# A change to a kernel

A Trainium2 kernel in raw Bass. Each change is traced through the code before it is run; then its result is given, and at the end why.

## The inputs

From the reference program:

~~~python
kernel_name = 'mk_gnn_preln_d2_gnn_r8_d3d61d'
~~~

The reference program's inputs, by name, type and shape:

~~~text
x: float32 [1250, 1024]
src: int32 [20000]
dst: int32 [20000]
edge_weight: float32 [20000]
L0_gnn_wenc: float32 [500, 1024]
L0_gnn_benc: float32 [500]
L0_gnn_wdec: float32 [1024, 500]
L0_gnn_bdec: float32 [1024]
L0_gnn_conv_weight: float32 [500, 500]
L0_gnn_lin_weight: float32 [500, 500]
L1_gnn_W: float32 [1024, 1024]
L1_gnn_b: float32 [1024]
~~~

## The kernel

This version passes the check below. Parts that the changes do not touch are left out, as marked.

~~~python
from contextlib import ExitStack
import concourse.bass as bass
from concourse import mybir
ALU = mybir.AluOpType
ACT = mybir.ActivationFunctionType
AX = mybir.AxisListType.X
F32 = mybir.dt.float32
F32R = mybir.dt.float32r
F16 = mybir.dt.float16
BF16 = mybir.dt.bfloat16
I32 = mybir.dt.int32
U32 = mybir.dt.uint32
NODES, D, F, EDGES = 1250, 1024, 500, 20000
P = 128
T = 10
KD = D // P
KF = 4
FP = KF * P
B = 2 * P
NB = 5
S = 500
NS = 3
W = 25
NW = NODES // W
WS = S // W
WC = W * T
SUB = 5
SD = W // SUB
KC = SD * T
ROWS = NODES // SD
EP = 125
RG = ROWS // EP
ALIGN = 8
ROW = 128
HC = EDGES // ALIGN // EP
CH = EDGES // EP
RING = 3
UNITS = 4
STG = 4
XBANKS = 6
LATE = 2
XRING = 4
WPARTS = 3
LAG = 3
SIGS = 4
FIRST = 6
ZRING = 9
AHEAD = 2
HSCALE = 1024.0
MAGIC = 12582912.0
EPS = 1e-5
KEY, SLO, W1, W2, W3 = range(5)
QS = ((0, 4), (4, 8), (8, 10))
W1_LOADS = 4
W1_CUTS = {(0, 0): (0, 1, 2, 3, 4), (0, 1): (5,), (0, 2): (6,), (0, 3): (7,)}
def tile_rows(t):
    return min(P, NODES - P * t)
def feat_rows(f):
    return min(P, F - P * f)
def block_cols(b):
    return min(B, NODES - B * b)
def agg_cols(n):
    return min(S, NODES - S * n)
def schedule():
    def turn(b):
        return [("t", b, q) for q in range(KD // 2)]
    def statistics(a, b):
        return [("stats", t) for t in range(a, b)] + [("roots", a, b)]
    def norms(b):
        return [("norm", 2 * b), ("norm", 2 * b + 1)]
    def encoder(b):
        return [("e", b, f) for f in range(KF)]
    def mix(*lists):
        return [s for _, _, s in sorted(((j + 0.5) / len(l), i, s) for i, l in enumerate(lists) for j, s in enumerate(l))]
    cut_we = [("cut", "we", k) for k in range(KD)]
    cut_wc = [("cut", "wc", k) for k in range(KF)]
    cut_wl = [("cut", "wl", k) for k in range(KF)]
    steps = statistics(0, 2) + norms(0) + turn(0) + [("lo", *s) for s in turn(0)] + cut_we + statistics(2, 4)
    dense = encoder(0)[:2] + norms(1) + [("edges",)] + turn(1) + encoder(0)[2:] + statistics(4, 6) + norms(2) + turn(2)
    dense += mix(encoder(1), statistics(6, 8) + norms(3)) + turn(3) + mix(encoder(2), statistics(8, 10) + norms(4)) + turn(4)
    dense += [("load", "wc")] + encoder(3) + cut_wc + encoder(4) + [("load", "wl")]
    dense += [("g", t) for t in range(5)] + mix(cut_wl, [("g", t) for t in range(5, T)])
    cost = {"t": 0.8, "e": 2.5, "g": 2.6}
    stream = [(0, ("hot", 0)), (0, ("hot", 1))]
    for w in range(NW):
        stream += [(w, ("win", w))]
        if w == WS + STG:
            stream += [(w, ("raw", 0))]
        if w + 2 < NW:
            stream += [(w, ("hot", w + 2))]
    begin = dense.index(("t", 1, KD // 2 - 1)) + 1
    total, spent, late = sum(cost.get(s[0], 0.0) for s in dense[begin:]), 0.0, []
    for i, s in enumerate(dense + [("end",)]):
        while stream and i >= begin and (stream[0][0] * total <= spent * NW or s[0] == "end"):
# ... lines 95 to 107 left out
            steps += [("lo", *late.pop(0))]
    steps += [("lo", *g) for g in late]
    turned = [("c", t, q) for t in range(T) for q in range(len(QS))]
    steps += [("swl", 0), ("general",)]
    for n in range(NS):
        if n:
            steps += [("swl", n)]
        units = [("unit", n, k) for k in range(T)]
        steps += units[:AHEAD]
        for k in range(T):
# ... lines 118 to 131 left out
        steps += [("s", n)]
    assert not turned
    for t in range(T):
        steps += [("p", t), ("stats1", t), ("roots1", t, t + 1), ("norm1", t)]
        if t:
            steps += [("h1lo", t - 1)]
    steps += [("h1lo", T - 1), ("load", "w1")]
# ... lines 139 to 147 left out
def build(nc, x, edge_rows, heads_dst, nat_src, nat_dst, nat_w,
          wenc, benc, wdec, wconv, wlin, w1, b1, out):
    adj = nc.dram_tensor("adj_scratch", (P, NW, WC), F32).ap()
    rest = nc.dram_tensor("rest_scratch", (P, T, NODES), F16).ap()
    STEPS = schedule()
    banks_of, before_in_bank, accs, his, last, turns = {}, {}, {}, {}, {}, {}
    def bank_for(g, first, n):
        i = turns.get((first, n), 0)
        turns[first, n] = i + 1
        banks_of[g] = first + i % n
        before_in_bank[g] = last.get(banks_of[g])
        last[banks_of[g]] = g
    dense = (0, XBANKS)
    for s in STEPS:
        if s[0] == "p":
            dense = (0, 8)
        if s[0] == "swl":
            for f in range(KF):
                bank_for(("s", s[1], f), *dense)
        elif s[0] == "c":
            bank_for(s, XBANKS, 8 - XBANKS)
        elif s[0] in ("t", "e", "g", "z", "bias", "edges"):
            bank_for(s, *dense)
        elif s[0] in ("p", "o"):
# ... lines 172 to 180 left out
    with ExitStack() as ctx:
        base = (nc.sbuf_base + 31) // 32 * 32
        def at(name, shape, dt, off):
            n = 1
            for s in shape[1:]:
                n *= s
            assert base + off + n * (2 if dt in (F16, BF16) else 4) <= nc.sbuf_usable_end, name
            return nc.alloc_sbuf_tensor_at(name, shape, dt, offset=base + off)
        def sem(name):
            return ctx.enter_context(nc.semaphore(name))
        top = [0]
        def small(name, shape, dt):
            n = 1
            for s in shape[1:]:
                n *= s
            off = top[0]
            top[0] += (n * (2 if dt in (F16, BF16) else 4) + 31) // 32 * 32
            return at(name, shape, dt, off)
        kkey = small("kkey", [128, ROWS, 2], BF16)
        skey = small("skey", [128, ROWS, 2], BF16)
        wq = small("wq", [128, ROWS, WPARTS, 2], BF16)
# ... lines 202 to 212 left out
        benc_c = small("benc_c", [P, KF], F32)
        stats = small("stats", [P, 2, 2, 6], F32)
        mv = small("mv", [P, T, 2], F32)
        std = small("std", [P, T], F32)
        rstd = small("rstd", [P, T], F32)
        nbias = small("nbias", [P, T], F32)
        deg = small("deg", [P, T], F32)
        dsq = small("dsq", [P, T], F32)
        dis = small("dis", [P, T], F32)
        dis_s = small("dis_s", [P, T], F32)
        dis_u = small("dis_u", [P, T], F32)
        dis16 = small("dis16", [P, T, 2], F16)
        csum = small("csum", [P, T], F32)
        cb = small("cb", [P, T], F32)
        epsc = small("epsc", [P, 1], F32)
        wbase = small("wbase", [EP, RG], F32)
        start_f = small("start_f", [EP, RG], F32)
        start = small("start", [EP, RG], U32)
# ... lines 231 to 233 left out
        R_HT = (top[0] + 31) // 32 * 32
        R_C = R_HT + 40000
        R_H0T = R_HT + 65536 + 4 * B * ZRING
        R_STG = R_H0T + 32768
        R_RAW = R_STG + 4000 + SIGS * B * 4
        R_G = R_RAW + 20000
        R_OX = R_G + 40960
        R_X = R_OX + (RING * SUB * (256 + 8 * KC) + 31) // 32 * 32
        R_END = R_X + XRING * 4096
        assert R_C + 32768 <= R_H0T and base + R_END <= nc.sbuf_usable_end, (base + R_END, nc.sbuf_usable_end)
        hT = [at(f"hT{i}", [P, KF, NODES], F32R, R_HT + 20000 * i) for i in range(2)]
        cnt = at("cnt", [P, T, NODES], F16, R_C)
# ... lines 246 to 248 left out
        o_src = at("o_src", [128, RING, SUB, 128], BF16, R_OX)
        o_key = at("o_key", [128, RING, SUB, 1 + WPARTS, KC], BF16, R_OX + RING * SUB * 256)
        we = [at(f"we{i}", [P, KD, F], F32R, R_G + 16000 * i) for i in range(2)]
        h0 = at("h0", [P, XRING, D], F32, R_X)
        edges = at("edges", [EP, RG, 3, ROW], I32, R_RAW)
        er = [at(f"er{i}", [EP, RG, ROW], F32, R_RAW + 3072 + 1024 * i) for i in range(5)]
        fld = at("fld", [EP, 5, RG, ROW], BF16, R_RAW + 3072 + 1024 * 5)
# ... lines 256 to 258 left out
        before = at("before", [EP, HC, ROWS], F16, R_C)
        wc = [at(f"wc{i}", [P, KF, F], F32R, R_X + 8000 * i) for i in range(2)]
        g_ = [at(f"g{i}", [P, T, F], F32R, R_G + 20000 * i) for i in range(2)]
        wl = [at(f"wl{i}", [P, KF, F], F32R, R_H0T + 8000 * i) for i in range(2)]
# ... lines 263 to 272 left out
        wd = [at("wd_hi", [P, KF, D], F32R, R_C + 16384), at("wd_lo", [P, KF, D], F32R, R_C)]
# ... lines 274 to 282 left out
        cut_of = {
            "we": (at("we_raw", [P, KD, F], F32, R_G + 16000), we),
            "wc": (at("wc_raw", [P, KF, F], F32, R_X + 8000), wc),
            "wl": (at("wl_raw", [P, KF, F], F32, R_H0T + 8000), wl),
            "wd": (at("wd_raw", [P, KF, D], F32, R_C), wd),
            "w1": (at("w1_raw", [P, KD, D], F32, R_HT + 32768), w1s),
        }
        bank = [ctx.enter_context(nc.psum_tensor(f"bank{i}", [128, 512], F32)) for i in range(8)]
        wbank = bank[XBANKS:]
# ... lines 292 to 294 left out
        benc_in = sem("benc_in")
        b1_in = sem("b1_in")
        x_in = [sem(f"x_in{t}") for t in range(T)]
        cut_in = {n: sem(f"{n}_in") for n in ("we", "wc", "wl", "wd")}
        w1_in = [sem(f"w1_in{i}") for i in range(W1_LOADS)]
        raw_in = [sem(f"raw_in{n}") for n in range(NS)]
        raw_again = sem("raw_again")
# ... lines 302 to 304 left out
        iotas = sem("iotas")
# ... lines 306 to 310 left out
        fields_turned = sem("fields_turned")
        cols_ready = sem("cols_ready")
        cap_acc = sem("cap_acc")
        missed_ready = sem("missed_ready")
        key_ready = sem("key_ready")
        pair_ready = sem("pair_ready")
# ... lines 317 to 319 left out
        bias_rows = sem("bias_rows")
# ... lines 321 to 325 left out
        cut_ready = {n: sem(f"{n}_ready") for n in ("we", "wc", "wl", "wd", "w1")}
        sig_ready = sem("sig_ready")
        mv_ready = sem("mv_ready")
        std_ready = sem("std_ready")
        deg_parts = sem("deg_parts")
        deg_sums = sem("deg_sums")
        dsq_ready = sem("dsq_ready")
        rstd_ready = sem("rstd_ready")
        relu_ready = sem("relu_ready")
        wl_used = sem("wl_used")
# ... lines 336 to 353 left out
        block = ctx.enter_context(nc.Block())
        def acc_done(eng, g):
            eng.wait_ge(acc_ready, accs[g] + 1)
        def hi_done(eng, g):
            eng.wait_ge(hi_ready, his[g] + 1)
        def read_done(eng, g):
            eng.wait_ge(bank_free, accs[g] + 1)
        def cut_done(eng, name, k):
            eng.wait_ge(cut_ready[name], k + 1)
        roots = {(i, t): n + 1 for n, (i, t0, t1) in enumerate(
            [(int(s[0] == "roots1"), *s[1:]) for s in STEPS if s[0] in ("roots", "roots1")]) for t in range(t0, t1)}
        def cut_lo(eng, ops, s):
            raw_w, parts = cut_of[s[1]]
            eng.wait_ge(cut_hi, cuts[s] + 1)
            ops.tensor_tensor(parts[1][:, s[2], :], raw_w[:, s[2], :], parts[0][:, s[2], :].bitcast(F32),
                              ALU.subtract).then_inc(cut_ready[s[1]], 1)
        def loaded(eng, name, k):
            eng.wait_ge(w1_in[k * W1_LOADS // KD] if name == "w1" else cut_in[name], 16)
        def z_free(eng, b, k):
            i = b * KD + k - ZRING
            if i >= 0:
                acc_done(eng, ("o", 2 * (i // KD) + 1, 1))
        @block.sync
        def _(sp):
            def rows(a, t):
                return a[P * t:P * t + tile_rows(t), :]
            def load_raw(n, done):
                sp.dma_start(raw[:, 0:agg_cols(n) // W, :, :].rearrange("p w s d -> p w (s d)"),
                             adj[:, WS * n:WS * n + agg_cols(n) // W, :]).then_inc(done, 16)
            sp.dma_start(heads_i[:], heads_dst).then_inc(heads_in, 16)
            for t in range(XRING):
                sp.dma_start(h0[0:tile_rows(t), t, :], rows(x, t)).then_inc(x_in[t], 16)
                if t == 1:
                    sp.dma_start(cut_of["we"][0][:], wenc.rearrange("(k p) f -> p k f", p=P)).then_inc(cut_in["we"], 16)
                    sp.dma_start(benc_c[:], benc).then_inc(benc_in, 16)
            for s in STEPS:
                if s[0] == "win":
                    w = s[1]
# ... lines 392 to 407 left out
                elif s[0] == "t" and s[2] == KD // 2 - 1:
                    acc_done(sp, s)
                    for t in range(2 * s[1] + XRING, min(2 * s[1] + XRING + 2, T)):
                        sp.dma_start(h0[0:tile_rows(t), t % XRING, :], rows(x, t)).then_inc(x_in[t], 16)
                elif s == ("load", "wc"):
                    acc_done(sp, ("t", NB - 1, KD // 2 - 1))
                    sp.dma_start(cut_of["wc"][0][:], wconv.rearrange("(k p) f -> p k f", p=P)).then_inc(cut_in["wc"], 16)
                elif s == ("load", "wl"):
                    acc_done(sp, ("e", NB - 1, KF - 1))
                    sp.dma_start(cut_of["wl"][0][:], wlin.rearrange("(k p) f -> p k f", p=P)).then_inc(cut_in["wl"], 16)
                elif s == ("load", "w1"):
                    acc_done(sp, ("p", T - 1, 1))
# ... lines 420 to 472 left out
        def _(pool):
            def iota(o, pattern, first, step):
                nc.gpsimd.iota(o, pattern, base=first, channel_multiplier=step,
                               allow_small_or_imprecise_dtypes=True).then_inc(iotas, 1)
            iota(lane[:], [[1, 128]], 0, 0)
            iota(pcol[:], [[0, 1]], 0, 1)
            iota(firsts[:], [[SD, ROWS]], 0, 0)
            iota(wbase[:], [[-SD * EP, RG]], 0, -SD)
            iota(iota_s[:], [[1, 128]], 0, 0)
            iota(iota_k[:], [[1, WC]], 1, 0)
            nc.gpsimd.memset(epsc[:], EPS).then_inc(iotas, 1)
            nc.gpsimd.memset(ones[:], 1.0).then_inc(iotas, 1)
            nc.gpsimd.memset(ones16[:], 1.0).then_inc(iotas, 1)
            pool.wait_ge(starts_ready, 1)
            for j in range(RG):
                nc.gpsimd.indirect_dma_start(edges[:, j, :, :].rearrange("p f e -> p (f e)"), None, edge_rows,
                                             bass.IndirectOffsetOnAxis(ap=start[:, j:j + 1], axis=0)).then_inc(rows_in, 16)
            pool.wait_ge(iotas, 9)
            for s in STEPS:
                if s[0] == "edges":
                    nc.gpsimd.memset(hT[0][96:128, KF - 1, :].bitcast(F32), 1.0).then_inc(bias_rows, 1)
                    nc.gpsimd.memset(hT[1][96:128, KF - 1, :].bitcast(F32), 0.0).then_inc(bias_rows, 1)
                elif s[0] == "general":
                    pool.wait_ge(missed_ready, 1)
                    m = pool.value_load(missed[0:1, 0:1], min_val=0, max_val=1)
                    with pool.If(m != 0):
                        pool.wait_ge(stage_ready, NW)
                        nc.gpsimd.memset(dacc[:], 0.0).then_inc(gen_deg, 1)
                        with pool.Fori(0, NW) as w:
                            pool.wait_ge(gen_deg, w + 1)
                            pool.wait_ge(gen_stage, 3 * w + 3)
                            nc.gpsimd.tensor_tensor(dacc[:], dacc[:], stage[:, 1, :], ALU.add).then_inc(gen_deg, 1)
                        pool.wait_ge(gen_deg, NW + 1)
                    pool.wait_ge(stage_ready, NW)
                elif s[0] == "o":
                    t = s[1]
                    n = tile_rows(t)
                    pool.wait_ge(bt_ready, t + 1)
                    pool.wait_ge(h1_ready, T)
                    nc.gpsimd.tensor_tensor(x1[t][0:n, :], x1[t][0:n, :], bt[0:n, :], ALU.add).then_inc(xo_ready, 1)
        @block.scalar
        def _(act):
            for s in STEPS:
                if s[0] == "norm":
                    t = s[1]
                    n = tile_rows(t)
                    act.wait_ge(rstd_ready, t + 1)
                    nc.scalar.activation(h0[0:n, t % XRING, :], h0[0:n, t % XRING, :], ACT.Relu, bias=nbias[0:n, t:t + 1],
                                         scale=rstd[0:n, t:t + 1]).then_inc(relu_ready, 1)
                elif s[0] in ("roots", "roots1"):
                    t0, t1 = s[1:]
                    act.wait_ge(iotas, 9)
                    act.wait_ge(mv_ready, T * (s[0] == "roots1") + t1)
                    n = tile_rows(t1 - 1)
                    if n < P and t1 - t0 > 1:
                        nc.scalar.activation(std[:, t0:t1 - 1], mv[:, t0:t1 - 1, 1], ACT.Sqrt, bias=epsc[:])
                        t0 = t1 - 1
                    nc.scalar.activation(std[0:n, t0:t1], mv[0:n, t0:t1, 1], ACT.Sqrt, bias=epsc[0:n, :]).then_inc(std_ready, 1)
                elif s[0] == "degrees":
                    act.wait_ge(deg_sums, 1)
                    nc.scalar.activation(dsq[:], deg[:], ACT.Sqrt).then_inc(dsq_ready, 1)
                elif s[0] == "cut":
                    raw_w, parts = cut_of[s[1]]
                    loaded(act, s[1], s[2])
                    if s[1:] == ("w1", 0):
                        act.wait_ge(h1_ready, T)
                    nc.scalar.copy(parts[0][:, s[2], :], raw_w[:, s[2], :]).then_inc(cut_hi, 1)
                elif s[0] == "t":
                    b, q = s[1:]
# ... lines 542 to 547 left out
                elif s[0] == "e":
# ... lines 549 to 554 left out
                    if b == 0:
                        act.wait_ge(bias_rows, 2)
                    nc.scalar.activation(hT[0][0:m, f, B * b:B * b + n], bank[banks_of[s]][0:m, 0:n], ACT.Sigmoid,
                                         bias=benc_c[0:m, f:f + 1])
                    nc.scalar.activation(sig[0:m, i, 0:n], bank[banks_of[s]][0:m, 0:n], ACT.Sigmoid,
                                         bias=benc_c[0:m, f:f + 1]).then_inc(sig_ready, 1)
                elif s[0] == "g":
                    t = s[1]
                    n = tile_rows(t)
                    acc_done(act, s)
                    nc.scalar.copy(g_[0][0:n, t, :], bank[banks_of[s]][0:n, 0:F]).then_inc(hi_ready, 1)
                elif s[0] == "edges":
                    act.wait_ge(fields_turned, 1)
                    for i in range(2):
                        ins = nc.scalar.copy(wq[:, :, i, :], wbank[1][:, ROWS * i:ROWS * (i + 1)].unsqueeze(2).broadcast_to([128, ROWS, 2]))
                    ins.then_inc(cols_ready, 1)
                elif s[0] == "win":
                    w = s[1]
                    act.wait_ge(pair_used, w + 1)
                    o = wbank[w % 2][:, 0:2 * WC].rearrange("p (i c s d) -> p c i s d", i=SUB, c=2, s=T)
                    nc.scalar.copy(cnt[:, :, W * w:W * w + W].rearrange("p s (i d) -> p i s d", i=SUB), o[:, 0]).then_inc(cnt_ready, 1)
                    if w >= STG:
                        act.wait_ge(stage_out[w % STG], 16 * (w // STG))
                    nc.scalar.copy(stage[:, w % STG, :].rearrange("p (s i d) -> p i s d", s=T, i=SUB), o[:, 1]).then_inc(stage_ready, 1)
                elif s[0] == "general":
                    act.wait_ge(missed_ready, 1)
# ... lines 581 to 613 left out
                elif s[0] == "s":
                    n = s[1]
                    c = agg_cols(n)
                    for f in range(KF):
                        g = ("s", n, f)
                        acc_done(act, g)
                        nc.scalar.copy(st[0][0:feat_rows(f), f, S * n:S * n + c], bank[banks_of[g]][0:feat_rows(f), 0:c]).then_inc(hi_ready, 1)
                elif s[0] == "norm1":
                    t = s[1]
                    n = tile_rows(t)
                    act.wait_ge(rstd_ready, T + t + 1)
                    nc.scalar.activation(h1[0][0:n, t, :], x1[t][0:n, :], ACT.Relu, bias=nbias[0:n, t:t + 1],
                                         scale=rstd[0:n, t:t + 1]).then_inc(h1_hi_ready, 1)
                    if t >= 2:
                        act.wait_ge(h1_ready, t - 1)
                    nc.scalar.activation(relu1[0:n, t % 2, :], x1[t][0:n, :], ACT.Relu, bias=nbias[0:n, t:t + 1],
                                         scale=rstd[0:n, t:t + 1]).then_inc(relu_ready, 1)
                elif s[0] == "z":
                    b, k = s[1:]
# ... lines 633 to 644 left out
        def _(dve):
            chain = [0]
            v = nc.vector
            def link(ins):
                chain[0] += 1
                ins.then_inc(vec, 1)
                dve.wait_ge(vec, chain[0])
            def divide(o, tmp, a, n):
                link(v.tensor_scalar(tmp, a, 1.0 / n, -(n - 1) / (2.0 * n), ALU.mult, ALU.add))
                link(v.tensor_scalar(o, tmp, MAGIC, MAGIC, ALU.add, ALU.subtract))
            def statistics(t, src, n, rows):
                for i in range(2):
                    if n > 1 and i == 0:
                        dve.wait_ge(mv_ready, n - 1)
                    ins = v.bn_stats(stats[0:rows, t % 2, i, :], src[:, 512 * i:512 * (i + 1)])
                link(ins)
                v.bn_aggr(mv[0:rows, t, :], stats[0:rows, t % 2, :, :].rearrange("p a b -> p (a b)")).then_inc(mv_ready, 1)
            def norm(t, scaled):
                n = tile_rows(t)
                dve.wait_ge(mv_ready, T * scaled + t + 1)
                dve.wait_ge(std_ready, roots[scaled, t])
                r, m = rstd[0:n, t:t + 1], nbias[0:n, t:t + 1]
                link(v.reciprocal(r, std[0:n, t:t + 1]))
                if scaled:
                    link(v.tensor_tensor(r, r, dis_s[0:n, t:t + 1], ALU.mult))
                v.scalar_tensor_tensor(m, mv[0:n, t, 0:1], -1.0, r, ALU.mult, ALU.mult).then_inc(rstd_ready, 1)
            dve.wait_ge(iotas, 9)
            v.tensor_scalar(ident16[:], lane[:], pcol[:], None, ALU.is_equal)
            v.tensor_scalar(identb[:], lane[:], pcol[:], None, ALU.is_equal)
            v.tensor_scalar(ident[:], lane[:], pcol[:], None, ALU.is_equal).then_inc(idents, 1)
            dve.wait_ge(idents, 1)
            dve.wait_ge(heads_in, 16)
            link(v.tensor_copy(heads[:], heads_i[:]))
            for c in range(HC):
                ins = v.tensor_scalar(before[:, c, :], firsts[:], heads[:, c:c + 1], None, ALU.is_gt)
            ins.then_inc(before_ready, 1)
            dve.wait_ge(starts_acc, 1)
            link(v.tensor_scalar(start_f[:], wbank[1][0:EP, 2 * ROWS + 2:2 * ROWS + 2 + RG], -1.0, 0.0, ALU.add, ALU.max))
            v.tensor_copy(start[:], start_f[:]).then_inc(starts_ready, 1)
            for s in STEPS:
                if s[0] == "stats":
                    t = s[1]
                    n = tile_rows(t)
                    dve.wait_ge(x_in[t], 16)
                    statistics(t, h0[0:n, t % XRING, :], t, n)
                elif s[0] == "norm":
                    norm(s[1], 0)
                elif s[0] == "cut":
                    cut_lo(dve, v, s)
                elif s[0] == "edges":
                    dve.wait_ge(rows_in, 16 * RG)
                    wt = edges[:, :, 2, :].bitcast(F32)
                    sf, df, a, b, r = [e[:] for e in er]
# ... lines 698 to 711 left out
                    link(v.scalar_tensor_tensor(a, b, float(SD), df, ALU.mult, ALU.add))
                    v.scalar_tensor_tensor(f[KEY], a, 1.0, sf, ALU.add, ALU.mult).then_inc(fields_ready, 1)
                elif s == ("lo", "edges"):
                    s = s[1:]
                    acc_done(dve, s)
                    v.tensor_copy(wq[:, :, 2, :], bank[banks_of[s]][:, 0:ROWS].unsqueeze(2).broadcast_to([128, ROWS, 2])).then_inc(bank_free, 1)
                    dve.wait_ge(cap_acc, 1)
                    for i, o in enumerate((kkey, skey)):
                        ins = v.tensor_copy(o[:], wbank[0][:, ROWS * i:ROWS * (i + 1)].unsqueeze(2).broadcast_to([128, ROWS, 2]))
                    ins.then_inc(cols_ready, 1)
                    v.tensor_scalar(missed[:], wbank[0][0:1, 2 * ROWS:2 * ROWS + 1], float(EDGES), None, ALU.is_lt).then_inc(missed_ready, 1)
                    dve.wait_ge(cols_ready, 2)
                elif s[0] == "hot":
                    w = s[1]
                    if w >= RING:
# ... lines 727 to 734 left out
                    v.tensor_tensor(o_src[:, r, :, :].rearrange("p w (c i) -> p w c i", i=2), lanes,
                                    skey[:, ws, :].unsqueeze(2).broadcast_to([128, SUB, 64, 2]), ALU.is_equal)
                    dve.wait_ge(key_ready, w + 1)
                    for i in range(WPARTS):
                        ins = v.tensor_tensor(o_key[:, r, :, 1 + i, :].rearrange("p w (c i) -> p w c i", i=2), key,
                                              wq[:, ws, i, :].unsqueeze(2).broadcast_to([128, SUB, KC // 2, 2]), ALU.mult)
                    ins.then_inc(pair_ready, 1)
                elif s[:2] == ("lo", "t"):
                    s = s[1:]
                    b, q = s[1:]
# ... lines 745 to 769 left out
                        def glink(ins):
                            n[0] += 1
                            ins.then_inc(gen_fields, 1)
                            dve.wait_ge(gen_fields, n[0])
# ... lines 774 to 787 left out
                        def keyed(m_, rel, hi_, width):
                            v.tensor_scalar(a, rel, 0.0, None, ALU.is_ge).then_inc(gen_fields, 1)
                            dve.wait_ge(gen_fields, m_ + 1)
                            v.scalar_tensor_tensor(a, rel, float(width), a, ALU.is_lt, ALU.mult).then_inc(gen_fields, 1)
                            dve.wait_ge(gen_fields, m_ + 2)
                            v.scalar_tensor_tensor(d_, hi_, float(width), rel, ALU.mult, ALU.add).then_inc(gen_fields, 1)
                            dve.wait_ge(gen_fields, m_ + 3)
                            v.scalar_tensor_tensor(key, d_, 1.0, a, ALU.add, ALU.mult).then_inc(gen_fields, 1)
# ... lines 796 to 879 left out
                elif s[0] == "p":
# ... lines 881 to 883 left out
                    for i in range(2):
                        g = ("p", t, i)
                        half = slice(512 * i, 512 * (i + 1))
                        acc_done(dve, g)
                        v.tensor_tensor(x1[t][0:n, half], bank[banks_of[g]][0:n, :], x1[t][0:n, half], ALU.add).then_inc(bank_free, 1)
                elif s[0] == "stats1":
                    t = s[1]
                    read_done(dve, ("p", t, 1))
                    statistics(t, x1[t][0:tile_rows(t), :], T + t, tile_rows(t))
                elif s[0] == "norm1":
                    norm(s[1], 1)
                elif s[0] == "h1lo":
                    t = s[1]
                    n = tile_rows(t)
# ... lines 898 to 900 left out
                elif s[0] == "bias":
                    acc_done(dve, s)
                    pc = bank[banks_of[s]][:, 0:2 * T].rearrange("p (t i) -> p t i", i=2)
                    v.tensor_reduce(csum[:], pc, AX, ALU.add).then_inc(bank_free, 1)
                    read_done(dve, s)
                    v.tensor_tensor(cb[:], csum[:], dis_u[:], ALU.mult).then_inc(cb_ready, 1)
# ... lines 907 to 924 left out
        def _(pe):
            def take(g):
                if before_in_bank[g] is not None:
                    read_done(pe, before_in_bank[g])
                elif banks_of[g] >= XBANKS:
                    pe.wait_ge(stage_ready, NW)
                return bank[banks_of[g]]
            def product(o, lhs, rhs, first, last):
                pe.matmul(o, lhs[0], rhs[0], start=first, stop=False, skip_group_check=True)
                pe.matmul(o, lhs[0], rhs[1], start=False, stop=False, skip_group_check=True)
                return pe.matmul(o, lhs[1], rhs[0], start=False, stop=last, skip_group_check=True)
# ... lines 936 to 1006 left out
            for s in STEPS:
# ... lines 1008 to 1032 left out
                elif s[0] == "t":
# ... lines 1034 to 1036 left out
                    for i in range(2):
                        for j in range(2):
                            k, t = 2 * q + i, 2 * b + j
                            n = tile_rows(t)
                            ins = pe.transpose(o[:, B * i + P * j:B * i + P * j + n], h0[0:n, t % XRING, 128 * k:128 * (k + 1)],
                                               ident[0:n, 0:n])
                    ins.then_inc(acc_ready, 1)
                elif s[0] == "e":
# ... lines 1045 to 1068 left out
                        def pair(k, first):
                            pe.wait_ge(gen_pair, k + 1)
                            key, o = gen_key[:], wbank[0]
                            pe.matmul(o[:, 0:WC], gen_src[0][:], key, start=first, stop=False, skip_group_check=True)
                            for part in gen_src[1:]:
                                ins = pe.matmul(o[:, WC:2 * WC], part[:], key, start=False, stop=False, skip_group_check=True)
                            ins.then_inc(gen_used, 1)
                        def counted(k, first):
                            pe.wait_ge(gen_pair, k + NW * CH + 1)
                            pe.matmul(wbank[0][:, 0:WC], gen_src[0][:], gen_key[:], start=first, stop=False,
                                      skip_group_check=True).then_inc(gen_used, 1)
# ... lines 1080 to 1090 left out
                        pe.wait_ge(gen_rest, 2 * NW)
                    pe.wait_ge(missed_ready, 1)
                elif s[0] == "swl":
                    n = s[1]
                    c = agg_cols(n)
                    for f in range(KF):
                        m = feat_rows(f)
                        o = take(("s", n, f))[0:m, 0:c]
                        for k in range(KF):
                            cut_done(pe, "wl", k)
                            r = feat_rows(k)
                            ins = product(o, [wl[i][0:r, k, P * f:P * f + m] for i in range(2)],
                                          [hT[i][0:r, k, S * n:S * n + c] for i in range(2)], k == 0, False)
                    ins.then_inc(wl_used, 1)
                elif s[0] == "sk":
                    n, k = s[1:]
                    u = n * T + k
# ... lines 1108 to 1151 left out
def kernel(**inputs):
# ... lines 1153 to 1156 left out
    def rows(v, pad):
        v = np.concatenate([v, np.full(ROW + ALIGN, pad, v.dtype)]).view(np.int32)
        return np.lib.stride_tricks.sliding_window_view(v, ROW)[0:EDGES + ALIGN:ALIGN]
    def natural(v):
        return np.ascontiguousarray(v.reshape(EP, CH))
    def padded(v):
        return np.ascontiguousarray(np.concatenate([v, np.zeros((FP - len(v), *v.shape[1:]), v.dtype)]))
# ... lines 1164 to 1175 left out
    args = [nc.dram_tensor(n, v.shape, mybir.dt.from_np(v.dtype), kind="ExternalInput").ap() for n, v in arrays.items()]
    out = nc.dram_tensor("out", (NODES, D), F32, kind="ExternalOutput").ap()
# ... lines 1178 to 1181 left out
~~~

## The check

Each version is built for the chip and then run in the instruction-level simulator with its race detector on. The run must end, and the outputs must be finite and agree with the reference within bounds. A version can fail by a data race, a semaphore race, a deadlock, NaN or inf, wrong values, a read of memory that it has not written, or a refusal by the build. The simulator fills memory that was never written with NaN and refuses most reads of bytes that still belong to an earlier tile.

## Change 1, to the kernel above

~~~diff
--- before.py
+++ after.py
@@ -30,7 +30,7 @@
 ROWS = NODES // SD
 EP = 125
 RG = ROWS // EP
-ALIGN = 8
+ALIGN = 16
 ROW = 128
 HC = EDGES // ALIGN // EP
 CH = EDGES // EP
@@ -39,7 +39,7 @@
 STG = 4
 XBANKS = 6
 LATE = 2
-XRING = 4
+XRING = 6
 WPARTS = 3
 LAG = 3
 SIGS = 4
@@ -65,7 +65,7 @@
     def turn(b):
         return [("t", b, q) for q in range(KD // 2)]
     def statistics(a, b):
-        return [("stats", t) for t in range(a, b)] + [("roots", a, b)]
+        return [("stats", t) for t in range(a, b)] + [("scale", a, b)]
     def norms(b):
         return [("norm", 2 * b), ("norm", 2 * b + 1)]
     def encoder(b):
@@ -75,12 +75,16 @@
     cut_we = [("cut", "we", k) for k in range(KD)]
     cut_wc = [("cut", "wc", k) for k in range(KF)]
     cut_wl = [("cut", "wl", k) for k in range(KF)]
-    steps = statistics(0, 2) + norms(0) + turn(0) + [("lo", *s) for s in turn(0)] + cut_we + statistics(2, 4)
-    dense = encoder(0)[:2] + norms(1) + [("edges",)] + turn(1) + encoder(0)[2:] + statistics(4, 6) + norms(2) + turn(2)
-    dense += mix(encoder(1), statistics(6, 8) + norms(3)) + turn(3) + mix(encoder(2), statistics(8, 10) + norms(4)) + turn(4)
-    dense += [("load", "wc")] + encoder(3) + cut_wc + encoder(4) + [("load", "wl")]
-    dense += [("g", t) for t in range(5)] + mix(cut_wl, [("g", t) for t in range(5, T)])
-    cost = {"t": 0.8, "e": 2.5, "g": 2.6}
+    steps = [("stats", 0), ("starts",), ("stats", 1), ("scale", 0, 2)] + norms(0) + turn(0) + [("lo", *s) for s in turn(0)] + cut_we
+    dense = encoder(0)[:2] + statistics(2, 4) + norms(1) + encoder(0)[2:] + turn(1) + [("edges",)]
+    for b in range(1, NB - 1):
+        dense += mix(statistics(2 * b + 2, 2 * b + 4) + norms(b + 1), encoder(b)[:2]) + turn(b + 1)
+        if b == NB - 2:
+            dense += [("load", "wc")]
+        dense += encoder(b)[2:]
+    dense += mix(encoder(NB - 1), cut_wc) + [("load", "wl")]
+    dense += [("g", t) for t in range(5)] + mix(cut_wl, [("g", t) for t in range(5, T)]) + [("swl", 0, f) for f in range(KF)]
+    cost = {"e": 1.1, "g": 2.0, "swl": 1.5}
     stream = [(0, ("hot", 0)), (0, ("hot", 1))]
     for w in range(NW):
         stream += [(w, ("win", w))]
@@ -88,7 +92,7 @@
             stream += [(w, ("raw", 0))]
         if w + 2 < NW:
             stream += [(w, ("hot", w + 2))]
-    begin = dense.index(("t", 1, KD // 2 - 1)) + 1
+    begin = dense.index(("edges",)) + 1
     total, spent, late = sum(cost.get(s[0], 0.0) for s in dense[begin:]), 0.0, []
     for i, s in enumerate(dense + [("end",)]):
         while stream and i >= begin and (stream[0][0] * total <= spent * NW or s[0] == "end"):
@@ -108,10 +112,10 @@
             steps += [("lo", *late.pop(0))]
     steps += [("lo", *g) for g in late]
     turned = [("c", t, q) for t in range(T) for q in range(len(QS))]
-    steps += [("swl", 0), ("general",)]
+    steps += [("general",)]
     for n in range(NS):
         if n:
-            steps += [("swl", n)]
+            steps += [("swl", n, f) for f in range(KF)]
         units = [("unit", n, k) for k in range(T)]
         steps += units[:AHEAD]
         for k in range(T):
@@ -132,7 +136,7 @@
         steps += [("s", n)]
     assert not turned
     for t in range(T):
-        steps += [("p", t), ("stats1", t), ("roots1", t, t + 1), ("norm1", t)]
+        steps += [("p", t), ("stats1", t), ("roots1", t), ("norm1", t)]
         if t:
             steps += [("h1lo", t - 1)]
     steps += [("h1lo", T - 1), ("load", "w1")]
@@ -162,8 +166,7 @@
         if s[0] == "p":
             dense = (0, 8)
         if s[0] == "swl":
-            for f in range(KF):
-                bank_for(("s", s[1], f), *dense)
+            bank_for(("s", s[1], s[2]), *dense)
         elif s[0] == "c":
             bank_for(s, XBANKS, 8 - XBANKS)
         elif s[0] in ("t", "e", "g", "z", "bias", "edges"):
@@ -224,6 +227,7 @@
         dis16 = small("dis16", [P, T, 2], F16)
         csum = small("csum", [P, T], F32)
         cb = small("cb", [P, T], F32)
+        minus_half = small("minus_half", [P, 2], F32)
         epsc = small("epsc", [P, 1], F32)
         wbase = small("wbase", [EP, RG], F32)
         start_f = small("start_f", [EP, RG], F32)
@@ -239,7 +243,7 @@
         R_G = R_RAW + 20000
         R_OX = R_G + 40960
         R_X = R_OX + (RING * SUB * (256 + 8 * KC) + 31) // 32 * 32
-        R_END = R_X + XRING * 4096
+        R_END = R_X + 4 * 4096
         assert R_C + 32768 <= R_H0T and base + R_END <= nc.sbuf_usable_end, (base + R_END, nc.sbuf_usable_end)
         hT = [at(f"hT{i}", [P, KF, NODES], F32R, R_HT + 20000 * i) for i in range(2)]
         cnt = at("cnt", [P, T, NODES], F16, R_C)
@@ -249,7 +253,7 @@
         o_src = at("o_src", [128, RING, SUB, 128], BF16, R_OX)
         o_key = at("o_key", [128, RING, SUB, 1 + WPARTS, KC], BF16, R_OX + RING * SUB * 256)
         we = [at(f"we{i}", [P, KD, F], F32R, R_G + 16000 * i) for i in range(2)]
-        h0 = at("h0", [P, XRING, D], F32, R_X)
+        h0 = [at(f"h0_{i}", [P, D], F32, R_X + 4096 * i if i < 4 else R_G + 32768 + 4096 * (i - 4)) for i in range(XRING)]
         edges = at("edges", [EP, RG, 3, ROW], I32, R_RAW)
         er = [at(f"er{i}", [EP, RG, ROW], F32, R_RAW + 3072 + 1024 * i) for i in range(5)]
         fld = at("fld", [EP, 5, RG, ROW], BF16, R_RAW + 3072 + 1024 * 5)
@@ -295,7 +299,8 @@
         benc_in = sem("benc_in")
         b1_in = sem("b1_in")
         x_in = [sem(f"x_in{t}") for t in range(T)]
-        cut_in = {n: sem(f"{n}_in") for n in ("we", "wc", "wl", "wd")}
+        cut_in = {n: sem(f"{n}_in") for n in ("wc", "wl", "wd")}
+        we_in = [sem(f"we_in{i}") for i in range(2)]
         w1_in = [sem(f"w1_in{i}") for i in range(W1_LOADS)]
         raw_in = [sem(f"raw_in{n}") for n in range(NS)]
         raw_again = sem("raw_again")
@@ -327,6 +332,8 @@
         sig_ready = sem("sig_ready")
         mv_ready = sem("mv_ready")
         std_ready = sem("std_ready")
+        var_ready = sem("var_ready")
+        power_ready = sem("power_ready")
         deg_parts = sem("deg_parts")
         deg_sums = sem("deg_sums")
         dsq_ready = sem("dsq_ready")
@@ -360,15 +367,14 @@
             eng.wait_ge(bank_free, accs[g] + 1)
         def cut_done(eng, name, k):
             eng.wait_ge(cut_ready[name], k + 1)
-        roots = {(i, t): n + 1 for n, (i, t0, t1) in enumerate(
-            [(int(s[0] == "roots1"), *s[1:]) for s in STEPS if s[0] in ("roots", "roots1")]) for t in range(t0, t1)}
         def cut_lo(eng, ops, s):
             raw_w, parts = cut_of[s[1]]
             eng.wait_ge(cut_hi, cuts[s] + 1)
             ops.tensor_tensor(parts[1][:, s[2], :], raw_w[:, s[2], :], parts[0][:, s[2], :].bitcast(F32),
                               ALU.subtract).then_inc(cut_ready[s[1]], 1)
         def loaded(eng, name, k):
-            eng.wait_ge(w1_in[k * W1_LOADS // KD] if name == "w1" else cut_in[name], 16)
+            done = {"w1": w1_in[k * W1_LOADS // KD], "we": we_in[k * 2 // KD]}.get(name) or cut_in[name]
+            eng.wait_ge(done, 16)
         def z_free(eng, b, k):
             i = b * KD + k - ZRING
             if i >= 0:
@@ -382,10 +388,11 @@
                              adj[:, WS * n:WS * n + agg_cols(n) // W, :]).then_inc(done, 16)
             sp.dma_start(heads_i[:], heads_dst).then_inc(heads_in, 16)
             for t in range(XRING):
-                sp.dma_start(h0[0:tile_rows(t), t, :], rows(x, t)).then_inc(x_in[t], 16)
-                if t == 1:
-                    sp.dma_start(cut_of["we"][0][:], wenc.rearrange("(k p) f -> p k f", p=P)).then_inc(cut_in["we"], 16)
-                    sp.dma_start(benc_c[:], benc).then_inc(benc_in, 16)
+                sp.dma_start(h0[t][0:tile_rows(t), :], rows(x, t)).then_inc(x_in[t], 16)
+                if t in (1, 3):
+                    ks = slice(KD // 4 * (t - 1), KD // 4 * (t + 1))
+                    sp.dma_start(cut_of["we"][0][:, ks, :], wenc.rearrange("(k p) f -> p k f", p=P)[:, ks, :]).then_inc(we_in[t // 2], 16)
+            sp.dma_start(benc_c[:], benc).then_inc(benc_in, 16)
             for s in STEPS:
                 if s[0] == "win":
                     w = s[1]
@@ -408,7 +415,7 @@
                 elif s[0] == "t" and s[2] == KD // 2 - 1:
                     acc_done(sp, s)
                     for t in range(2 * s[1] + XRING, min(2 * s[1] + XRING + 2, T)):
-                        sp.dma_start(h0[0:tile_rows(t), t % XRING, :], rows(x, t)).then_inc(x_in[t], 16)
+                        sp.dma_start(h0[t % XRING][0:tile_rows(t), :], rows(x, t)).then_inc(x_in[t], 16)
                 elif s == ("load", "wc"):
                     acc_done(sp, ("t", NB - 1, KD // 2 - 1))
                     sp.dma_start(cut_of["wc"][0][:], wconv.rearrange("(k p) f -> p k f", p=P)).then_inc(cut_in["wc"], 16)
@@ -483,15 +490,22 @@
             nc.gpsimd.memset(epsc[:], EPS).then_inc(iotas, 1)
             nc.gpsimd.memset(ones[:], 1.0).then_inc(iotas, 1)
             nc.gpsimd.memset(ones16[:], 1.0).then_inc(iotas, 1)
+            nc.gpsimd.memset(mv[:], 1.0).then_inc(iotas, 1)
+            nc.gpsimd.memset(minus_half[:], -0.5).then_inc(iotas, 1)
+            pool.wait_ge(iotas, 11)
+            nc.gpsimd.memset(hT[0][96:128, KF - 1, :].bitcast(F32), 1.0).then_inc(bias_rows, 1)
+            nc.gpsimd.memset(hT[1][96:128, KF - 1, :].bitcast(F32), 0.0).then_inc(bias_rows, 1)
+            pool.wait_ge(bias_rows, 2)
             pool.wait_ge(starts_ready, 1)
             for j in range(RG):
                 nc.gpsimd.indirect_dma_start(edges[:, j, :, :].rearrange("p f e -> p (f e)"), None, edge_rows,
                                              bass.IndirectOffsetOnAxis(ap=start[:, j:j + 1], axis=0)).then_inc(rows_in, 16)
-            pool.wait_ge(iotas, 9)
+            pool.wait_ge(iotas, 11)
             for s in STEPS:
-                if s[0] == "edges":
-                    nc.gpsimd.memset(hT[0][96:128, KF - 1, :].bitcast(F32), 1.0).then_inc(bias_rows, 1)
-                    nc.gpsimd.memset(hT[1][96:128, KF - 1, :].bitcast(F32), 0.0).then_inc(bias_rows, 1)
+                if s[0] == "scale":
+                    t0, t1 = s[1:]
+                    pool.wait_ge(var_ready, t0 // 2 + 1)
+                    nc.gpsimd.tensor_tensor(std[:, t0:t1], dis[:, t0:t1], minus_half[:, 0:t1 - t0], ALU.pow).then_inc(power_ready, 1)
                 elif s[0] == "general":
                     pool.wait_ge(missed_ready, 1)
                     m = pool.value_load(missed[0:1, 0:1], min_val=0, max_val=1)
@@ -512,22 +526,19 @@
                     nc.gpsimd.tensor_tensor(x1[t][0:n, :], x1[t][0:n, :], bt[0:n, :], ALU.add).then_inc(xo_ready, 1)
         @block.scalar
         def _(act):
+            act.wait_ge(iotas, 11)
             for s in STEPS:
                 if s[0] == "norm":
                     t = s[1]
                     n = tile_rows(t)
-                    act.wait_ge(rstd_ready, t + 1)
-                    nc.scalar.activation(h0[0:n, t % XRING, :], h0[0:n, t % XRING, :], ACT.Relu, bias=nbias[0:n, t:t + 1],
+                    act.wait_ge(rstd_ready, t // 2 + 1)
+                    nc.scalar.activation(h0[t % XRING][0:n, :], h0[t % XRING][0:n, :], ACT.Relu, bias=nbias[0:n, t:t + 1],
                                          scale=rstd[0:n, t:t + 1]).then_inc(relu_ready, 1)
-                elif s[0] in ("roots", "roots1"):
-                    t0, t1 = s[1:]
-                    act.wait_ge(iotas, 9)
-                    act.wait_ge(mv_ready, T * (s[0] == "roots1") + t1)
-                    n = tile_rows(t1 - 1)
-                    if n < P and t1 - t0 > 1:
-                        nc.scalar.activation(std[:, t0:t1 - 1], mv[:, t0:t1 - 1, 1], ACT.Sqrt, bias=epsc[:])
-                        t0 = t1 - 1
-                    nc.scalar.activation(std[0:n, t0:t1], mv[0:n, t0:t1, 1], ACT.Sqrt, bias=epsc[0:n, :]).then_inc(std_ready, 1)
+                elif s[0] == "roots1":
+                    t = s[1]
+                    n = tile_rows(t)
+                    act.wait_ge(mv_ready, T + t + 1)
+                    nc.scalar.activation(std[0:n, t:t + 1], mv[0:n, t:t + 1, 1], ACT.Sqrt, bias=epsc[0:n, :]).then_inc(std_ready, 1)
                 elif s[0] == "degrees":
                     act.wait_ge(deg_sums, 1)
                     nc.scalar.activation(dsq[:], deg[:], ACT.Sqrt).then_inc(dsq_ready, 1)
@@ -564,9 +575,9 @@
                     acc_done(act, s)
                     nc.scalar.copy(g_[0][0:n, t, :], bank[banks_of[s]][0:n, 0:F]).then_inc(hi_ready, 1)
                 elif s[0] == "edges":
-                    act.wait_ge(fields_turned, 1)
-                    for i in range(2):
-                        ins = nc.scalar.copy(wq[:, :, i, :], wbank[1][:, ROWS * i:ROWS * (i + 1)].unsqueeze(2).broadcast_to([128, ROWS, 2]))
+                    act.wait_ge(cap_acc, 1)
+                    for o, i, c in ((kkey[:], 0, 0), (skey[:], 0, ROWS), (wq[:, :, 0, :], 1, 0), (wq[:, :, 1, :], 1, ROWS)):
+                        ins = nc.scalar.copy(o, wbank[i][:, c:c + ROWS].unsqueeze(2).broadcast_to([128, ROWS, 2]))
                     ins.then_inc(cols_ready, 1)
                 elif s[0] == "win":
                     w = s[1]
@@ -621,7 +632,7 @@
                 elif s[0] == "norm1":
                     t = s[1]
                     n = tile_rows(t)
-                    act.wait_ge(rstd_ready, T + t + 1)
+                    act.wait_ge(rstd_ready, T // 2 + t + 1)
                     nc.scalar.activation(h1[0][0:n, t, :], x1[t][0:n, :], ACT.Relu, bias=nbias[0:n, t:t + 1],
                                          scale=rstd[0:n, t:t + 1]).then_inc(h1_hi_ready, 1)
                     if t >= 2:
@@ -659,16 +670,15 @@
                     ins = v.bn_stats(stats[0:rows, t % 2, i, :], src[:, 512 * i:512 * (i + 1)])
                 link(ins)
                 v.bn_aggr(mv[0:rows, t, :], stats[0:rows, t % 2, :, :].rearrange("p a b -> p (a b)")).then_inc(mv_ready, 1)
-            def norm(t, scaled):
+            def norm1(t):
                 n = tile_rows(t)
-                dve.wait_ge(mv_ready, T * scaled + t + 1)
-                dve.wait_ge(std_ready, roots[scaled, t])
+                dve.wait_ge(mv_ready, T + t + 1)
+                dve.wait_ge(std_ready, t + 1)
                 r, m = rstd[0:n, t:t + 1], nbias[0:n, t:t + 1]
                 link(v.reciprocal(r, std[0:n, t:t + 1]))
-                if scaled:
-                    link(v.tensor_tensor(r, r, dis_s[0:n, t:t + 1], ALU.mult))
+                link(v.tensor_tensor(r, r, dis_s[0:n, t:t + 1], ALU.mult))
                 v.scalar_tensor_tensor(m, mv[0:n, t, 0:1], -1.0, r, ALU.mult, ALU.mult).then_inc(rstd_ready, 1)
-            dve.wait_ge(iotas, 9)
+            dve.wait_ge(iotas, 11)
             v.tensor_scalar(ident16[:], lane[:], pcol[:], None, ALU.is_equal)
             v.tensor_scalar(identb[:], lane[:], pcol[:], None, ALU.is_equal)
             v.tensor_scalar(ident[:], lane[:], pcol[:], None, ALU.is_equal).then_inc(idents, 1)
@@ -678,17 +688,26 @@
             for c in range(HC):
                 ins = v.tensor_scalar(before[:, c, :], firsts[:], heads[:, c:c + 1], None, ALU.is_gt)
             ins.then_inc(before_ready, 1)
-            dve.wait_ge(starts_acc, 1)
-            link(v.tensor_scalar(start_f[:], wbank[1][0:EP, 2 * ROWS + 2:2 * ROWS + 2 + RG], -1.0, 0.0, ALU.add, ALU.max))
-            v.tensor_copy(start[:], start_f[:]).then_inc(starts_ready, 1)
             for s in STEPS:
                 if s[0] == "stats":
                     t = s[1]
                     n = tile_rows(t)
                     dve.wait_ge(x_in[t], 16)
-                    statistics(t, h0[0:n, t % XRING, :], t, n)
-                elif s[0] == "norm":
-                    norm(s[1], 0)
+                    statistics(t, h0[t % XRING][0:n, :], t, n)
+                elif s[0] == "starts":
+                    dve.wait_ge(starts_acc, 1)
+                    link(v.tensor_scalar(start_f[:], wbank[1][0:EP, 2 * ROWS + 2:2 * ROWS + 2 + RG], -1.0, 0.0, ALU.add, ALU.max))
+                    v.tensor_copy(start[:], start_f[:]).then_inc(starts_ready, 1)
+                elif s[0] == "scale":
+                    t0, t1 = s[1:]
+                    dve.wait_ge(mv_ready, t1)
+                    y, q, var = std[:, t0:t1], dsq[:, t0:t1], dis[:, t0:t1]
+                    v.tensor_scalar(var, mv[:, t0:t1, 1], EPS, None, ALU.add).then_inc(var_ready, 1)
+                    dve.wait_ge(power_ready, t0 // 2 + 1)
+                    link(v.scalar_tensor_tensor(q, y, -0.5, y, ALU.mult, ALU.mult))
+                    link(v.tensor_tensor(q, q, var, ALU.mult))
+                    link(v.scalar_tensor_tensor(rstd[:, t0:t1], q, 1.5, y, ALU.add, ALU.mult))
+                    v.scalar_tensor_tensor(nbias[:, t0:t1], mv[:, t0:t1, 0], -1.0, rstd[:, t0:t1], ALU.mult, ALU.mult).then_inc(rstd_ready, 1)
                 elif s[0] == "cut":
                     cut_lo(dve, v, s)
                 elif s[0] == "edges":
@@ -715,12 +734,8 @@
                     s = s[1:]
                     acc_done(dve, s)
                     v.tensor_copy(wq[:, :, 2, :], bank[banks_of[s]][:, 0:ROWS].unsqueeze(2).broadcast_to([128, ROWS, 2])).then_inc(bank_free, 1)
-                    dve.wait_ge(cap_acc, 1)
-                    for i, o in enumerate((kkey, skey)):
-                        ins = v.tensor_copy(o[:], wbank[0][:, ROWS * i:ROWS * (i + 1)].unsqueeze(2).broadcast_to([128, ROWS, 2]))
-                    ins.then_inc(cols_ready, 1)
+                    dve.wait_ge(cols_ready, 1)
                     v.tensor_scalar(missed[:], wbank[0][0:1, 2 * ROWS:2 * ROWS + 1], float(EDGES), None, ALU.is_lt).then_inc(missed_ready, 1)
-                    dve.wait_ge(cols_ready, 2)
                 elif s[0] == "hot":
                     w = s[1]
                     if w >= RING:
@@ -735,10 +750,9 @@
                     v.tensor_tensor(o_src[:, r, :, :].rearrange("p w (c i) -> p w c i", i=2), lanes,
                                     skey[:, ws, :].unsqueeze(2).broadcast_to([128, SUB, 64, 2]), ALU.is_equal)
                     dve.wait_ge(key_ready, w + 1)
-                    for i in range(WPARTS):
-                        ins = v.tensor_tensor(o_key[:, r, :, 1 + i, :].rearrange("p w (c i) -> p w c i", i=2), key,
-                                              wq[:, ws, i, :].unsqueeze(2).broadcast_to([128, SUB, KC // 2, 2]), ALU.mult)
-                    ins.then_inc(pair_ready, 1)
+                    shape = [128, SUB, WPARTS, KC // 2, 2]
+                    v.tensor_tensor(o_key[:, r, :, 1:, :].rearrange("p w n (c i) -> p w n c i", i=2), key.unsqueeze(2).broadcast_to(shape),
+                                    wq[:, ws, :, :].unsqueeze(3).broadcast_to(shape), ALU.mult).then_inc(pair_ready, 1)
                 elif s[:2] == ("lo", "t"):
                     s = s[1:]
                     b, q = s[1:]
@@ -891,7 +905,7 @@
                     read_done(dve, ("p", t, 1))
                     statistics(t, x1[t][0:tile_rows(t), :], T + t, tile_rows(t))
                 elif s[0] == "norm1":
-                    norm(s[1], 1)
+                    norm1(s[1])
                 elif s[0] == "h1lo":
                     t = s[1]
                     n = tile_rows(t)
@@ -1038,7 +1052,7 @@
                         for j in range(2):
                             k, t = 2 * q + i, 2 * b + j
                             n = tile_rows(t)
-                            ins = pe.transpose(o[:, B * i + P * j:B * i + P * j + n], h0[0:n, t % XRING, 128 * k:128 * (k + 1)],
+                            ins = pe.transpose(o[:, B * i + P * j:B * i + P * j + n], h0[t % XRING][0:n, 128 * k:128 * (k + 1)],
                                                ident[0:n, 0:n])
                     ins.then_inc(acc_ready, 1)
                 elif s[0] == "e":
@@ -1091,17 +1105,16 @@
                         pe.wait_ge(gen_rest, 2 * NW)
                     pe.wait_ge(missed_ready, 1)
                 elif s[0] == "swl":
-                    n = s[1]
-                    c = agg_cols(n)
-                    for f in range(KF):
-                        m = feat_rows(f)
-                        o = take(("s", n, f))[0:m, 0:c]
-                        for k in range(KF):
-                            cut_done(pe, "wl", k)
-                            r = feat_rows(k)
-                            ins = product(o, [wl[i][0:r, k, P * f:P * f + m] for i in range(2)],
-                                          [hT[i][0:r, k, S * n:S * n + c] for i in range(2)], k == 0, False)
-                    ins.then_inc(wl_used, 1)
+                    n, f = s[1:]
+                    c, m = agg_cols(n), feat_rows(f)
+                    o = take(("s", n, f))[0:m, 0:c]
+                    for k in range(KF):
+                        cut_done(pe, "wl", k)
+                        r = feat_rows(k)
+                        ins = product(o, [wl[i][0:r, k, P * f:P * f + m] for i in range(2)],
+                                      [hT[i][0:r, k, S * n:S * n + c] for i in range(2)], k == 0, False)
+                    if f == KF - 1:
+                        ins.then_inc(wl_used, 1)
                 elif s[0] == "sk":
                     n, k = s[1:]
                     u = n * T + k
~~~

### Trace

1. The diff, in order.
- `ALIGN` 8→16, so `HC` = 20000//16//125 = 10. `XRING` 4→6.
- Schedule: `scale` replaces `roots`; `starts` becomes a step; `dense` is reordered with `begin` right after `("edges",)`; `swl` is per f, and its n=0 part moves into `dense`. `roots1` loses its third field.
- Memory: `minus_half` is added (8 bytes). `h0` becomes six tensors, the last two at `R_G + 32768`. `R_END` keeps four slots.
- Semaphores: `we_in[2]`, `var_ready`, `power_ready`. The `roots` dict goes, and `loaded` uses a dict.
- Pool: memsets of `mv` and `minus_half`, earlier `bias_rows`, and a `pow`.
- ACT: waits for 11 `iotas`, pair counts of `rstd_ready`, and `edges` copies all four fields after `cap_acc`.
- DVE: `norm1`, `starts`, `scale`, a shorter `("lo","edges")`, and one three-part multiply in `hot`.
- PE: `h0[t % XRING]` and a per-f `swl`.

2. `ALIGN`. The input is padded by `ROW + ALIGN` = 144, giving 20144 values and 20017 windows. The slice `[0:20016:16]` gives 1251 rows, so start indices up to 1250 are in range. A group of five nodes averages 80 edges. A start can lie up to 16 edges early, leaving at least 112 places. A larger group sets `missed` and goes to the general branch, whose body is largely unchanged.

3. `h0` placement. `we` covers R_G to R_G+32000, and `we_raw` lies in its second half. Slots 4 and 5 cover R_G+32768 to R_G+40960, exactly the end before `R_OX`. `g_` spans 40000 bytes and overlays them. Slots 4 and 5 hold only tiles 4 and 5, last read by `t` of block 2. Every `g` follows that on PE, and ACT writes `g_[0]` after `acc_done(act, s)`, so the overlay is ordered. `wc` lies on slots 0 to 3; its load waits for `("t", NB - 1, KD // 2 - 1)`.

4. Tile loads. The prologue loads 0..5, block 0 loads 6 and 7 after its turn, block 1 loads 8 and 9, and block 2 an empty range. Tile 6 overwrites slot 0 only after `acc_done(sp, s)`, which covers the PE reads of tile 0. Each tile has its own `x_in`.

5. `we` halves: t=1 gives slice(0,4), t=3 gives slice(4,8). `loaded` picks `we_in[k*2//8]`, 0 for k<4 and otherwise 1. `w1_in[k * 4 // 8]` is evaluated eagerly and stays at most 3. `cut_in[name]` is reached only after `or`, so a missing "w1" or "we" key raises nothing.

6. Pool prologue. Six iotas and five memsets give 11, the new count in Pool, ACT and DVE. `mv` is filled with 1.0 before any `bn_aggr`, because DVE waits for 11. That closes the read of rows 98..127 of tile 9 in `mv[:, t0:t1, 1]`. The early `hT` memsets touch the last feature chunk, below `R_C`, so `before` is not hit. ACT waits `bias_rows` 2 at b = 0.

7. `scale`, first trip: DVE waits `mv_ready` 2 and writes `dis[:,0:2]`, `var_ready` becomes 1, Pool waits 1 and writes `std`, and DVE waits `power_ready` 1. At t0=8 both waits are for 5. The step y·(1.5 − 0.5·var·y²) is right for var+eps to the power −1/2. Each dependent pair is linked. `rstd_ready` ends at 5; ACT waits t//2+1, later `T // 2 + t + 1` = 6..15, matching one increment per `norm1`. `std_ready` now comes only from `roots1`, and t+1 matches. The Trainium skill does not say whether Pool takes `pow`; both operands are small fp32 SBUF tiles.

8. Could `starts` deadlock against `scale`? Pool waits `starts_ready` before its loop. DVE runs stats 0, `starts`, stats 1, then `scale`. The increment precedes the DVE wait for Pool, so there is no cycle. The later `stats` and `scale` steps wait on DMA, DVE and Pool only.

9. `edges` columns. `cols_ready` had two increments and now has one; DVE waits for 1. ACT copies `kkey` and `skey` from `wbank[0]`, then two weights from `wbank[1]`, and the last copy increments. DVE reads `missed` from `wbank[0]` after that wait, so the two engines do not meet in the bank. Whether `cap_acc` follows `fields_turned` on PE lies in omitted lines. DVE's own `wq[:, :, 2, :]` write is covered in `hot` if `key_ready` is raised by a later DVE instruction; that line is also left out.

10. Does `hot 0` come before `("lo","edges")`? At `i == begin` the test is 0*total <= 0, so `hot 0`, `hot 1` and `win 0` may be emitted at once. With `LAG = 3`, `edges` could still be in `late`. Formerly four turns separated them. A plain emission would let DVE read `wq[:, ws, 2]` unwritten. Lines 95 to 107 decide what is flushed before a stream step and are left out, so this stays open.

11. The merged multiply has shape [128,5,3,25,2]. Output free strides are 200, 50, 2, 1 and fold to two dims. `key` has 200, 0, 2, 1 and folds to three. `wq` has 6, 2, 0, 1; 6 = 3·2, so w and n fold to 15, leaving three. Thus each fits the three-dim patterns that the vector operand page of the Trainium skill names for tensor_tensor, provided the builder folds them. Values match: part n uses `wq[..., n, :]` and lands at 1+n.

12. `swl` per f. Four `bank_for` calls on banks 0..5 follow ten `g` groups. The four banks last held groups whose lo parts precede the final two late ones, so `take` can be met. `wl_used` still rises once per n. `cut_done("wl", k)` is satisfied in `dense`, since the mix places all cuts before `swl`.

13. Weighing. No printed line shows a fault. The riskiest new access is the Pool and DVE read of all rows of `mv`, closed by the memset with `dve.wait_ge(iotas, 11)`. What remains open is step 10, which would show as an unwritten read, then step 11, a build refusal. The forecast is a pass with moderate confidence.

Verdict before the run: it passes the check (chance of passing: 63 in 100).

### Result

The version passed the check. It also gave the right result on a Trainium2 chip.

## Why change 1 passed

A near version failed with a data race:

~~~text
RaceCondition: Serialization hazard (Pool instruction with Q7 core 6 writing SBUF partitions 96-111 then Pool instruction with Q7 core 0 writing SBUF partitions 96-111): the earlier instruction is Pool instruction #16 and engine Pool is only synchronized with Pool instructions through #4 when the current instruction issues; two Q7 cores both reading, or both writing, the same 16 SBUF partitions at the same time can corrupt data and hang the Pool engine (seen on trn2 hardware). Make the Pool engine wait for the earlier instruction's completion before it issues the current one.
Earlier instruction:
[cut]
~~~

From that version to this one:

~~~diff
--- before.py
+++ after.py
@@ -493,6 +493,8 @@
             nc.gpsimd.memset(mv[:], 1.0).then_inc(iotas, 1)
             nc.gpsimd.memset(minus_half[:], -0.5).then_inc(iotas, 1)
+            pool.wait_ge(iotas, 11)
             nc.gpsimd.memset(hT[0][96:128, KF - 1, :].bitcast(F32), 1.0).then_inc(bias_rows, 1)
             nc.gpsimd.memset(hT[1][96:128, KF - 1, :].bitcast(F32), 0.0).then_inc(bias_rows, 1)
+            pool.wait_ge(bias_rows, 2)
             pool.wait_ge(starts_ready, 1)
             for j in range(RG):
~~~

The delicate place is the early pair of Pool memsets on `hT[0][96:128, ...]` and `hT[1][96:128, ...]`. The deciding rule comes from the message: two Q7 cores must not write the same 16 partitions at once, and Pool must wait for the earlier instruction's completion. Cores count from the operand's start partition. A 128-partition memset such as `mv[:]` puts core 6 on partitions 96-111, while a memset starting at 96 puts core 0 there. The Trainium skill's GPSIMD page adds that consecutive Pool instructions are no barrier between cores.

`pool.wait_ge(iotas, 11)` makes all six iotas and five memsets finish first. The near version lacked it, and its message names exactly that direction: core 6 writing 96-111, then core 0. Likely the earlier instruction is one of the full-height memsets before the `hT` pair; the message does not print the pair.

The reverse order also occurs: core 0 on 96-111 in the `hT` memset, then core 6 in a later full-height Pool instruction such as the `pow` into `std`. `pool.wait_ge(bias_rows, 2)` closes that; removing it alone was not run.

In the kernel before the change, the `hT` memsets stood in the `edges` step, behind `pool.wait_ge(iotas, 9)`, which then covered all nine initial instructions. This version also gave the right result on a chip.

The trace in hindsight. The forecast was right. No step decided the real risk: step 6 checked addresses and counts of the early `hT` memsets, never the Q7 cores or the two Pool waits.

Step 3 is false in "ACT writes `g_[0]` after `acc_done(act, s)`, so the overlay is ordered": `g_[0]` ends at R_G+20000, below slot 4 at R_G+32768. The overlay is with `g_[1]`, R_G+20000 to R_G+40000.

Step 13 is false in "Pool and DVE read of all rows of `mv`": Pool's `pow` reads `dis` and `minus_half`; in the `scale` step only DVE reads `mv`.

Steps 9, 10 and 12 leaned on left-out lines. The pass settles, for this build, the doubts about `pow` on Pool, the merged multiply's shape and the `edges` order.

To carry over. When Pool instructions are moved next to others, compute which Q7 core serves each 16-partition group from each operand's start partition, and look for a completion wait wherever two different cores write the same group, in both directions.
